# A change to a kernel

A Trainium2 kernel in raw Bass. Each change is traced through the code before it is run; then its result is given, and at the end why.

## The inputs

From the reference program:

~~~python
kernel_name = 'mk_gnn_preln_d4_gnn_r64_111ab1'
~~~

The reference program's inputs, by name, type and shape:

~~~text
x: float32 [100000, 64]
src: int32 [50000]
dst: int32 [50000]
edge_type_16: int32 [50000]
L0_gnn_weight: float32 [16, 64, 64]
L1_gnn_Wl: float32 [3, 64, 64]
L1_gnn_Wr: float32 [3, 64, 64]
L1_gnn_b: float32 [3, 64]
L2_gnn_weight1: float32 [64, 64]
L2_gnn_weight2: float32 [64, 64]
L3_gnn_Wl1: float32 [128, 64]
L3_gnn_bl1: float32 [128]
L3_gnn_Wr1: float32 [128, 64]
L3_gnn_br1: float32 [128]
L3_gnn_att1: float32 [4, 32]
L3_gnn_bias1: float32 [128]
L3_gnn_Wl2: float32 [64, 128]
L3_gnn_bl2: float32 [64]
L3_gnn_Wr2: float32 [64, 128]
L3_gnn_br2: float32 [64]
L3_gnn_att2: float32 [1, 64]
L3_gnn_bias2: float32 [64]
~~~

## The kernel

This version passes the check below. Parts that the changes do not touch are left out, as marked.

~~~python
from contextlib import ExitStack
import numpy as np
import concourse.bass as bass
from concourse import mybir
ALU = mybir.AluOpType
ACT = mybir.ActivationFunctionType
F32 = mybir.dt.float32
F16 = mybir.dt.float16
I32 = mybir.dt.int32
AX_X = mybir.AxisListType.X
P = 128
N = 100000
# ... lines 13 to 21 left out
GROUPS = C // G4
# ... lines 23 to 57 left out
def build_program(nc, x, src, dst, etype, w0, wl, wr, wb, w1, w2, gwl1, gbl1, gwr1, gbr1, gatt1, gbias1,
                  gwl2, gbl2, gwr2, gbr2, gatt2, gbias2, out):
    with ExitStack() as ctx:
# ... lines 61 to 94 left out
        G = sb("G", [P, 2, C * D])
        XB = sb("XB", [P, 2, C * D])
        HH = sb("HH", [P, 2, C * D2])
        R = sb("R", [P, 2, C * D2])
        O = sb("O", [P, 2, C * D2])
        PG = sb("PG", [P, 2, PC * D])
        AT = sb("AT", [P, 2, 512])
        SX = sb("SX", [P, 2, 1024])
        XC = sb("XC", [P, C * D])
# ... lines 104 to 178 left out
        s_turned, s_copied = sem("groups_transposed"), sem("transposed_copied")
# ... lines 180 to 183 left out
        s_scan = sem("chunk_scanned")
        s_patch, s_patched = sem("patch_rows_gathered"), sem("patch_rows_scattered")
        s_prep, s_lone = sem("prep_step"), sem("lone_xl2_stored")
        s_exp, s_elu = sem("exponentials_made"), sem("elu_made")
# ... lines 188 to 211 left out
        ALL = GROUPS * CHUNKS
        def edge_units(v):
            made = [("step0", v), ("back2", v - 3)], [("step1", v - 1), ("sum", v - 1), ("back1", v - 2)], [("step2", v - 2), ("back0", v - 1)]
            return [[(stage, u) for stage, u in part if 0 <= u < ALL] for part in made]
        EDGE_UNITS = [unit for v in range(ALL + 3) for part in edge_units(v) for unit in part]
# ... lines 217 to 248 left out
        IN_LAYERS = Nodes([t[0:NP_, 0:NW] for t in upper] + [spare[0:NP_, j * NW:(j + 1) * NW] for j in range(3)],
                          [SX[0:NP_, j, :] for j in range(2)],
# ... lines 251 to 253 left out
        IN_ATT2 = Nodes([flat[0][0:NP_, j * NW:(j + 1) * NW] for j in range(7)],
# ... lines 255 to 257 left out
                        [[SX[:, k, 0:NW4] for k in range(2)], [SX[:, k, 512:512 + NW4] for k in range(2)],
# ... lines 259 to 264 left out
        def node_units(v, first=EARLY_GROUPS, end=NGROUPS):
            made = [("turn", v), ("step0", v - 1), ("step1", v - 2), ("step2", v - 3), ("back", v - 4)]
            return [(stage, first + w) for stage, w in made if 0 <= w < end - first]
# ... lines 268 to 285 left out
        FEATS_AT_ONCE = 8
# ... lines 287 to 293 left out
        HOT_P = [SX[:].bitcast(F16)[:, b, 0:HOT_COLS * P].rearrange("p (j n) -> p j n", n=P) for b in range(2)]
# ... lines 295 to 297 left out
        MASKED = [SX[:].rearrange("p b n -> p (b n)"), EE[:, 6:, :].rearrange("p k t -> p (k t)")[:, 0:2048]]
        counts, before = {}, {}
# ... lines 300 to 305 left out
        for k, layer in enumerate(LAYERS):
            normed = k >= 2
            plan(layer, ld=TURNS * 16, res=normed * TURNS * 16, st=(1 + normed) * TURNS * 16, tot=TURNS * 16, gath=TURNS * 16 * G4,
                 scan=CHUNKS, ready=GROUPS * CHUNKS + 1, group=GROUPS * CHUNKS + 1, done=(CHUNKS + 2) * normed, ln=normed, carry=1,
                 patch=(2 + normed) * 16, patched=(1 + normed) * 16)
        plan("att1", ld=TURNS * 16, st=TURNS * 16, gath=TURNS * 16 * G4, ready=CHUNKS, group=GROUPS * CHUNKS, patch=16)
        plan("sum1", ld=TURNS * 16, st=TURNS * 16, scan=C * CHUNKS, ready=2 * ALL + 1, group=GROUPS * CHUNKS + 1, carry=1,
             patch=16, patched=32)
        plan("att2", ld=TURNS * 16, done=CHUNKS, patch=16)
        plan("sum2", ld=2 * TURNS * 16, st=TURNS * 16, ready=ALL, carry=1, patch=32, patched=16)
# ... lines 316 to 319 left out
        for name in ("att1", "soft1", "sum1", "sum1 patch", "att2", "soft2", "sum2", "sum2 patch"):
# ... lines 321 to 323 left out
        SUM_LAG = 2
# ... lines 325 to 329 left out
        ELU = [AT[:, 0, :], AT[:, 1, :], XC[:, 0:512], XC[:, 512:1024]]
        TURNED_IN = (0, 1, 4, 5)
# ... lines 332 to 353 left out
        def _(sp):
# ... lines 355 to 432 left out
            def products_out(phase):
                def wait(i, b):
                    sp.wait_ge(s_out, before[phase, "group"] + AHEAD + GROUPS * (i + 1))
# ... lines 436 to 454 left out
            def layer_program(k, layer):
# ... lines 456 to 467 left out
                def body(i, b, last_it, first=False, more=True):
# ... lines 469 to 473 left out
                    if more:
                        sp.wait_ge(s_copied, before[layer, "group"] + GROUPS * (i + 1))
                        right_in(i + 2, b)
                    if not normed:
                        sp.wait_ge(s_out, before[layer, "group"] + AHEAD + GROUPS * (i + 1))
# ... lines 479 to 538 left out
            def sums(i, it, b, more=True):
                sp.wait_ge(s_scan, before["sum1", "scan"] + C * (i + 1))
# ... lines 541 to 543 left out
                products_out("sum1")(i, b)
# ... lines 545 to 547 left out
            for b in range(2):
                sums(CHUNKS - 2 + b, TURNS - 1, b, more=False)
                sp.wait_ge(s_rows[b], 32 * (TURNS + 1))
                sp.wait_ge(s_st[b], before["sum1", "st"] + 16 * TURNS)
            barrier()
            patched("sum1", 2)
# ... lines 554 to 599 left out
        def _(pool):
# ... lines 601 to 644 left out
                    settle()
                    with pool.Fori(0, TURNS) as it:
                        for b in range(2):
                            step.reset()
                            w = 2 * it + b
                            step(pool.tensor_copy(w_record, record[:, bass.ds(w * (4 * C), 4 * C)]))
                            step(pool.tensor_copy(w_place, places[:, bass.ds(w * C, C)]))
                            for j in range(C):
                                pool.indirect_dma_start(sort_rows, bass.IndirectOffsetOnAxis(ap=w_place[:, j:j + 1], axis=0),
                                                        w_record[:, 4 * j:4 * j + 4], None, bounds_check=ROWS - 1,
                                                        oob_is_err=False).then_inc(s_place[b], 16)
                            pool.wait_ge(s_place[b], bit * (TURNS * 16 * C) + it * (16 * C) + 16 * C)
                            settle()
                    pool.dma_start(record, sort_rows.rearrange("(p t) k -> p (t k)", t=TILES)).then_inc(s_move, 16)
                    moved_in_pass(3)
                    pool.drain().then_inc(s_moved, 1)
                step.reset()
            pool.wait_ge(s_order, 1)
            def keep_rows(turn):
                b, to = turn % 2, (xsrc, xdst)[turn // PCHUNKS]
                pool.wait_ge(s_pg[b], 16 * PC * (turn // 2 + 1))
                pool.dma_start(chunk(to, turn % PCHUNKS, PC * D), PG[:, b, :]).then_inc(s_pst[b], 16)
            for turn in range(2 * PCHUNKS):
                b, idx = turn % 2, (srci, dsti)[turn // PCHUNKS]
                if turn >= 2:
                    pool.wait_ge(*kept_rows(turn - 2))
                for j in range(PC):
                    at = turn % PCHUNKS * PC + j
                    gather(PG[:, b, j * D:(j + 1) * D], x, idx[:, at:at + 1], N - 1, s_pg[b])
                    if j == PC // 2 and turn and turn - 1 not in SP_KEEPS:
                        keep_rows(turn - 1)
            keep_rows(2 * PCHUNKS - 1)
            for b in range(2):
                pool.wait_ge(*kept_rows(2 * PCHUNKS - 2 + b))
            pool.wait_ge(s_info, 16)
            def after(phase):
                pool.wait_ge(bar, 4 * BAR[phase])
            def scatter(of, table_, idx, bound, signal):
                return pool.indirect_dma_start(table_, bass.IndirectOffsetOnAxis(ap=idx, axis=0), of, None,
                                               bounds_check=bound, oob_is_err=False).then_inc(signal, 16)
            at_tail, to_tail, last_tail = colsi[:, IX_FTG:IX_FTG + 1], colsi[:, IX_FT:IX_FT + 1], colsi[:, IX_LAST:IX_LAST + 1]
            to_tail4, last_tail4 = colsi[:, IX_FT4:IX_FT4 + 1], colsi[:, IX_LAST4:IX_LAST4 + 1]
            pool.iota(EE[:, 3, :].bitcast(I32), pattern=[[1, TILES]], base=0, channel_multiplier=TILES).then_inc(s_rows_id, 1)
            gather(PG[:, 0, 0:2], node_info, colsi[:, IX_LASTQ:IX_LASTQ + 1], P * LOB * HI - 1, s_patch)
            for t in range(TILES):
                if t == TILES - 48:
                    after("prep")
                    gather(XB[:, 0, 0:D], by_row(resid[0]), at_tail, ROWS - 1, s_first)
                if t == TILES - 24:
                    pool.wait_ge(s_fnorm, 1)
                    scatter(O[:, 0, 0:D], states[0], to_tail, ROWS - 1, s_fput)
                    scatter(XB[:, 0, 0:D], by_row(resid[0]), to_tail, ROWS - 1, s_fput)
                gather(INFO[:, t, :], node_info, srcq[:, t:t + 1], P * LOB * HI - 1, s_infog if t < INFO_LEFT else s_info_left)
            pool.wait_ge(s_fput, 32)
            def gathers(phase, table_, idx, free):
                for i in range(CHUNKS):
                    b = i % 2
                    if i >= 2:
                        free(i, i // 2, b)
                    at = (i if phase in LAYERS else CHUNKS - 1 - i) * C
                    for j in range(C):
                        gather(G[:, b, j * D:(j + 1) * D], table_, idx[:, at + j:at + j + 1], table_.shape[0] - 1, s_g[b][j // G4])
            for k, layer in enumerate(LAYERS):
                normed = k >= 2
                after(layer)
                gathers(layer, states[k][0:2 * ROWS, :], srcq, lambda i, it, b: pool.wait_ge(s_scan, before[layer, "scan"] - 1 + i))
                after(layer + " patch")
                gather(R[:, 0, 0:D], by_row(total[k + 1]), at_tail, ROWS - 1, s_patch)
                gather(HH[:, 0, D:D2], states[k][0:2 * ROWS, :], at_tail, ROWS - 1, s_patch)
                if normed:
                    gather(XB[:, 0, 0:D], by_row(resid[k - 2]), at_tail, ROWS - 1, s_patch)
                    pool.wait_ge(s_done, before[layer, "done"] + CHUNKS + 2)
                else:
                    pool.wait_ge(s_out, before[layer, "group"] + AHEAD + GROUPS * CHUNKS + 1)
                if k < 3:
                    scatter(O[:, 0, 0:D], states[k + 1], to_tail, ROWS - 1, s_patched)
                else:
                    scatter(O[:, 0, 0:D], states[3], to_tail4, 3 * ROWS - 1, s_patched)
                if normed:
                    scatter(XB[:, 0, 0:D], by_row(resid[k - 1]), to_tail, ROWS - 1, s_patched)
# ... lines 725 to 730 stand in the diff
            scatter(O[:, 0, 0:D], states_l2, to_tail, ROWS - 1, s_patched)
            scatter(O[:, 0, C * D:C * D + D], by_row(table_r2), to_tail, ROWS - 1, s_patched)
            after("att2")
            gather(VB[:], by_row(table_r2), last_tail, ROWS - 1, s_patch)
            for i in range(CHUNKS):
                if i >= 4:
                    pool.wait_ge(s_kept_near[i % 4], 16 * (i // 4))
                at = (CHUNKS - 1 - i) * C
                for j in range(C):
                    gather(NEAR[i % 4][:, j * D:(j + 1) * D], states_l2, dsti[:, at + j:at + j + 1], ROWS, s_near[i % 4])
            after("sum2")
            for i in range(CHUNKS):
                b = i % 2
                for j in range(C):
                    if j % G4 == 0:
                        pool.wait_ge(s_ready, before["sum2", "ready"] + GROUPS * i + j // G4 + 1)
                    scatter(O[:, b, j * D:(j + 1) * D], out, dstq[:, i * C + j:i * C + j + 1], N - 1, s_sc[b])
            after("sum2 patch")
            gather(R[:, 0, 0:D], by_row(total_g2), at_tail, ROWS - 1, s_patch)
            gather(XB[:, 0, 0:D], by_row(resid[2]), at_tail, ROWS - 1, s_patch)
            pool.wait_ge(s_sm, SM_STEPS)
            scatter(O[:, 0, 0:D], out, colsi[:, IX_OUT:IX_OUT + 1], N - 1, s_patched)
            pool.wait_ge(s_patched, counts["patched"])
        @block.vector
        def _(dve):
            step = Chain(dve, chv)
            barrier = Barrier(dve)
            cast, tt, ts = dve.tensor_copy, dve.tensor_tensor, dve.tensor_scalar
            def col(k):
                return cols[:, k:k + 1]
            def coli(k):
                return colsi[:, k:k + 1]
            step(dve.memset(zeroh[:], 0.0))
            step(dve.memset(ones[:], 1.0))
            step(dve.memset(epsc[:], EPS))
            step(dve.memset(onec[:], 1.0))
            dve.wait_ge(s_const, 5)
            step(cast(iota_h[:], XC[:, 0:HI + 1].bitcast(I32)))
            step(cast(relc[:], XC[:, 0:RELS // 2].bitcast(I32)))
            step(ts(relc[0:D], relc[0:D], 2.0, None, ALU.mult))
            step(ts(relc[D:P], relc[D:P], 2.0, 1.0, ALU.mult, ALU.add))
            dve.wait_ge(s_dst, 16 * 3)
            step(cast(number, dsti[:]))
            step(dve.memset(few[:], -1.0))
            step(tt(one[:, 1:], number[:, 0:TILES - 1], number[:, 1:], ALU.is_gt))
            step(dve.memset(one[:, 0:1], 0.0))
            dve.tensor_reduce(few[:, 0:1], one, AX_X, ALU.max).then_inc(s_ends, 1)
            dve.wait_ge(s_met, 1)
            ends, out_of_order = all_sums[0:1, :], masked[0:1, :]
            step(cast(ends, PS[0:1, 7, 0:P]))
            step(dve.memset(out_of_order, 0.0))
            step(tt(out_of_order[:, 1:], ends[:, 0:P - 1], PS[0:1, 7, P + 1:2 * P], ALU.is_gt))
            step(tt(out_of_order, out_of_order, PS[0:1, 7, 2 * P:3 * P], ALU.max))
            step(dve.tensor_reduce(few[0:1, 2:3], out_of_order, AX_X, ALU.max))
            cast(few[0:1, 3:4].bitcast(I32), few[0:1, 2:3]).then_inc(s_asked, 1)
            dve.wait_ge(s_asked, SETUP_ASKS)
            disorder = dve.value_load(few[0:1, 3:4].bitcast(I32), min_val=0, max_val=1)
            step.reset()
            with dve.If(disorder > 0):
                dve.wait_ge(s_in, 16 * 6)
                dve.wait_ge(s_moved, 1)
                step(cast(number, as_int.bitcast(I32)))
                for k, of in enumerate((dsti[:], dsti[:], srci[:], tmp[:].bitcast(I32))):
                    step(cast(fields_of[:, k, :], of))
                step(dve.memset(place, 1.0))
                with dve.Fori(0, BITS) as bit:
                    step.reset()
                    key = fields_of[:, 0, :]
                    step(ts(as_int.bitcast(I32), key, 1, None, ALU.bitwise_and))
                    step(cast(one, as_int.bitcast(I32)))
                    step(ts(key, key, 1, None, ALU.logical_shift_right))
                    step(ts(as_int, one, -1.0, 1.0, ALU.mult, ALU.add))
                    step(dve.memset(place, 1.0))
                    step(dve.tensor_tensor_scan(out=zeros, data0=place, data1=as_int, initial=0.0, op0=ALU.mult, op1=ALU.add))
                    cast(few[:, 0:1], zeros[:, TILES - 1:TILES]).then_inc(s_asked, 1)
                    dve.wait_ge(s_moved, bit * PASS_ASKS + 2)
                    step(dve.memset(few[:, 6:7], 0.0))
                    step(dve.tensor_reduce(few[:, 1:2], all_sums, AX_X, ALU.add))
                    step(tt(masked, all_sums, before_me, ALU.mult))
                    step(dve.tensor_reduce(few[:, 2:3], masked, AX_X, ALU.add))
# ... lines 811 to 961 left out
            def scans(out_, in_, flags, initial, width, n=C, backward=False):
                order = slice(None, None, -1) if backward else slice(None)
# ... lines 964 to 967 left out
            def by_parts(out_, in0, in1, op, size=G4):
                n = out_.shape[1]
                for at in range(0, n, size):
                    some = slice(at, min(at + size, n))
                    last = tt(out_[:, some], in0[:, some], in1[:, some], op)
# ... lines 973 to 1081 left out
            def source_rows(some, part):
                tail_at, out_of_src = INFO[:, some, 0], INFO[:, some, 1]
                row, own, s_p, s_t, spare_, of_dst = tmp[:, some], EE[:, 3, some], SRC_P[:, some], SRC_T[:, some], EE[:, 10, some], EE[:, 2, some]
# ... lines 1085 to 1088 left out
                step(cast(srcq[:, some], row))
# ... lines 1090 to 1100 left out
                step(cast(srci[:, some], own))
                step(cast(of_dst, dsti[:, some]))
                step(ts(row, row, float(ROWS), None, ALU.min))
                step(cast(dsti[:, some], row))
                step(tt(of_dst, of_dst, tail[:, some], ALU.mult))
                step(dve.scalar_tensor_tensor(out=of_dst, in0=rest[:, some], scalar=FAR, in1=of_dst, op0=ALU.mult, op1=ALU.add))
                step(cast(dstq[:, some], of_dst))
                dve.wait_ge(s_deg_root, part + 1)
                step(dve.reciprocal(rs_src[:, some], rs_src[:, some]))
            dve.wait_ge(s_infog, 16 * INFO_LEFT)
            source_rows(slice(0, INFO_LEFT), 0)
            dve.wait_ge(s_info_left, 16 * (TILES - INFO_LEFT))
            source_rows(slice(INFO_LEFT, TILES), 1)
# ... lines 1114 to 1117 left out
            def operands(k, i, b, g):
                some = slice(g * G4, (g + 1) * G4)
                r, (left, right) = cut(R[:, b, 0:CD])[:, some], (half[:, some] for half in halves(b, C))
# ... lines 1121 to 1131 left out
            def new_states(k, layer, part, i, b, first, n):
                some, rows_ = slice(first, first + n), slice(first * D, (first + n) * D)
                total_, spread_, dev, inv, shift, diff = (t[:, some] for t in RLN)
                stats_ = RSTATS[:, some]
                at = RNORMS + (k - 2) * (CHUNKS + 1) + part
                dve.wait_ge(s_out, before[layer, "group"] + AHEAD + GROUPS * i + (first + n) // G4)
# ... lines 1138 to 1189 left out
            for k, layer in enumerate(LAYERS):
                normed = k >= 2
                def rows_of(i, it, b, between=None):
# ... lines 1193 to 1195 left out
                    for g in range(GROUPS):
                        dve.wait_ge(s_g[b][g], before[layer, "gath"] + 16 * G4 * (it + 1))
                        if k == 3:
                            some = cut(G[:, b, g * G4 * D:(g + 1) * G4 * D])
                            step(tt(some, some, over(rs_src[:, bass.ds(i * C + g * G4, G4)], D), ALU.mult))
# ... lines 1201 to 1262 left out
                if normed:
                    dve.wait_ge(s_out, before[layer, "group"] + AHEAD + GROUPS * CHUNKS + 1)
# ... lines 1265 to 1299 left out
                for h in range(heads):
                    step(dve.scalar_tensor_tensor(out=Z[:, h, :], in0=first_seg[:], scalar=tz[:, 6, h:h + 1], in1=Z[:, h, :], op0=ALU.mult, op1=ALU.add))
                if spread:
                    for h in range(heads):
                        step(dve.tensor_tensor_scan(out=Y[:, h, ::-1], data0=rest[:, ::-1], data1=Z[:, h, ::-1], initial=0.0, op0=ALU.mult, op1=ALU.max))
                    ts(tz[:, 7, 0:heads], Y[:, 0:heads, 0], col(FT_HAS), None, ALU.mult).then_inc(s_sm, 1)
                    dve.wait_ge(s_sm, at + 10)
                    step(cast(tz[:, 5, 0:heads], PS[:, 3, 0:heads]))
                    for h in range(heads):
                        step(dve.scalar_tensor_tensor(out=Y[:, h, :], in0=last_seg[:], scalar=tz[:, 5, h:h + 1], in1=Y[:, h, :], op0=ALU.mult, op1=ALU.max))
                    return
                step(ts(Z[:, 0:heads, :], Z[:, 0:heads, :], 1e-16, None, ALU.add))
                step(dve.reciprocal(Z[:, 0:heads, :], Z[:, 0:heads, :]))
                step(tt(Y[:, 0:heads, :], Z[:, 0:heads, :], first_tail[:].unsqueeze(1).broadcast_to([P, heads, TILES]), ALU.mult))
                step(dve.tensor_reduce(tz[:, 5, 0:heads], Y[:, 0:heads, :], AX_X, ALU.add))
            def back(i):
                return i * (-1) + (CHUNKS - 1)
            dve.wait_ge(s_patch, before["att1", "patch"] + 16)
            step(cast(HH[:, 1, D:D2], VB[:]))
            def spread(phase, i, it, b, to, initial):
                dve.wait_ge(s_ld[b], before[phase, "ld"] + 16 * (it + 1))
                at = bass.ds(back(i) * C, C)
                step(by_parts(cut(XB[:, b, :]), cut(XB[:, b, :]), over(tail[:, at], D), ALU.mult))
                step(cast(st[:, 0, :], rest[:, at]))
                return scans(to, cut(XB[:, b, :]), st[:, 0, :], initial, D, backward=True)
            def operands1(i, it, b):
                step.reset()
                spread("att1", i, it, b, halves(b, C)[1], HH[:, 1 - b, D:D2]).then_inc(s_ready, 1)
                dve.wait_ge(s_ready, before["att1", "ready"] + 1 + i)
                step(dve.memset(col(SCR), 0.0))
            def scores1(i, it, b):
                dve.wait_ge(s_st[b], before["att1", "st"] + 16 * it)
                step(dve.memset(col(SCR), 0.0))
                for g in range(GROUPS):
                    k = (g + b * GROUPS) % 2
                    at = before["att1", "group"] + GROUPS * i + g
                    dve.wait_ge(s_sums, GROUPS * i + g + 1)
                    dve.scalar_tensor_tensor(out=SX[:, k, 0:512], in0=SX[:, k, 0:512], scalar=0.2, in1=SX[:, k, 0:512],
                                             op0=ALU.mult, op1=ALU.max).then_inc(s_leaky, 1)
                    dve.wait_ge(s_mult, at + 1 + AHEAD)
                    tt(cut(O[:, b, g * 512:(g + 1) * 512], D2), cut(PS[:, 6 + k, :], D2), bl1b[:].unsqueeze(1).broadcast_to([P, G4, D2]),
                       ALU.add).then_inc(s_out, 1)
                dve.wait_ge(s_scored, GROUPS * i + GROUPS)
                step(cast(Ea[:, :, bass.ds(back(i) * C, C)].rearrange("p h j -> p j h"), cut(PS[:, 2 + b, 0:C * HEADS], HEADS)))
            operands1(0, 0, 0)
            with dve.Fori(0, TURNS - 1) as it:
                operands1(2 * it + 1, it, 1)
                scores1(2 * it, it, 0)
                operands1(2 * it + 2, it + 1, 0)
                scores1(2 * it + 1, it, 1)
            operands1(CHUNKS - 1, TURNS - 1, 1)
            scores1(CHUNKS - 2, TURNS - 1, 0)
            scores1(CHUNKS - 1, TURNS - 1, 1)
            step.reset()
            barrier()
            softmax(HEADS, Ea, Eb, Ec, 0, spread=True)
            barrier()
            def weights(i, k):
                some, z = Ea[:, :, i * C:(i + 1) * C], Eb[:, :, i * C:(i + 1) * C]
                if 3 * i + k:
                    dve.wait_ge(s_rscaled, ALPHAS_BEFORE + 3 * i + k)
                if k == 0:
                    made = ts(z, z, 1e-16, None, ALU.add)
                elif k == 1:
                    made = dve.reciprocal(z, z)
                else:
                    made = tt(some, some, z, ALU.mult)
                made.then_inc(s_rscaled, 1)
            def weigh(n, half):
                i, g = divmod(n, GROUPS)
                b, first = i % 2, g * G4 + half * (G4 // 2)
                if g == 0 and half == 0:
                    dve.wait_ge(s_rscaled, ALPHAS_BEFORE + 3 * (i + 1))
                    dve.wait_ge(s_ld[b], before["sum1", "ld"] + 16 * (i // 2 + 1))
                rows_ = head_rows(XL[b][:, first * D2:(first + G4 // 2) * D2])
                share = Ea[:, :, i * C + first:i * C + first + G4 // 2].rearrange("p h j -> p j h").unsqueeze(3).broadcast_to(
                    [P, G4 // 2, HEADS, D2 // HEADS])
                tt(rows_, rows_, share, ALU.mult).then_inc(s_ready, 1)
            def sum_row(n, q):
                i, g = divmod(n, GROUPS)
# ... lines 1380 to 1385 stand in the diff
                    dve.wait_ge(s_scan, before["sum1", "scan"] + i * C + j)
# ... lines 1387 to 1420 stand in the diff
                step(dve.memset(REST[k], 0.0))
            dve.nop().then_inc(s_rest, 1)
            step(cast(by_feature(HH[:, 0, 0:CD])[:, :, 0], VB[:]))
            def node_slot(at):
                for j in slots_at(at):
                    k = EARLY + j
                    if j >= 1 and k - 1 < NCHUNKS:
                        node_scale(k - 1)
                    if k < NCHUNKS:
                        node_stats(k)
                    if j >= NLAG:
                        node_add(k - NLAG)
            def scores2(i, b):
                step.reset()
                one, two = HH[:, 0, 0:CD], HH[:, 1, 0:CD]
                at = slice((CHUNKS - 1 - i) * C, (CHUNKS - i) * C)
                dve.wait_ge(s_ld[b], before["att2", "ld"] + 16 * (i // 2 + 1))
                turned = by_feature(XC[:])
                step(by_parts(turned, XB[:, b, :].rearrange("p (t f) -> p f t", f=D), tail[:, at].unsqueeze(1).broadcast_to([P, D, C]), ALU.mult, FEATS_AT_ONCE))
                step(dve.scalar_tensor_tensor(out=turned[:, :, C - 1], in0=by_feature(one)[:, :, 0], scalar=rest[:, at.stop - 1:at.stop],
                                              in1=turned[:, :, C - 1], op0=ALU.mult, op1=ALU.add))
                node_slot(4 * i)
                dve.wait_ge(s_rest, i + 2)
                flags = REST[i % 2].rearrange("p f t -> p (f t)")
                for f in range(0, CD, FEATS_AT_ONCE * C):
                    some = slice(f, f + FEATS_AT_ONCE * C)
                    last = dve.tensor_tensor_scan(out=one[:, some][:, ::-1], data0=flags[:, some][:, ::-1], data1=XC[:, some][:, ::-1], initial=0.0,
                                                  op0=ALU.mult, op1=ALU.add)
                last.then_inc(s_scan2, 1)
                node_slot(4 * i + 1)
                dve.wait_ge(s_near[i % 4], 16 * C * (i // 4 + 1))
                step(dve.memset(col(SCR), 0.0))
                dve.wait_ge(s_scan2, i + 1)
                step(by_parts(cut(two), cut(NEAR[i % 4]), one.rearrange("p (f t) -> p t f", t=C), ALU.add))
                for g in range(GROUPS):
                    some = two[:, g * G4 * D:(g + 1) * G4 * D]
                    last = dve.scalar_tensor_tensor(out=some, in0=some, scalar=0.2, in1=some, op0=ALU.mult, op1=ALU.max)
                step(last)
                node_slot(4 * i + 2)
                step(by_parts(cut(two), cut(two), attb2[:].unsqueeze(1).broadcast_to([P, C, D]), ALU.mult))
                dve.tensor_reduce(Eb[:, 0, at], cut(two), AX_X, ALU.add).then_inc(s_done, 1)
                node_slot(4 * i + 3)
            for i in range(CHUNKS):
                scores2(i, i % 2)
            step.reset()
            barrier()
            softmax(1, Eb, Ea, Ec, SM_SECOND)
            barrier()
            def result(r, o, xb, n, inverse):
                step(by_parts(cut(o), cut(r), inverse, ALU.mult))
                step(by_parts(cut(o), cut(o), bias2b[:].unsqueeze(1).broadcast_to([P, n, D]), ALU.add))
                return by_parts(cut(o), cut(o), cut(xb), ALU.add)
            def weighted2(i, it, b, first=False):
                step.reset()
                dve.wait_ge(s_ld[b], before["sum2", "ld"] + 32 * (it + 1))
                if not first:
                    dve.wait_ge(s_st[b], before["sum2", "st"] + 16 * it)
                    dve.wait_ge(s_sc[b], it * (16 * C))
                step(dve.memset(col(SCR), 0.0))
                for g in range(GROUPS):
                    rows_, at = slice(g * G4 * D, (g + 1) * G4 * D), bass.ds(i * C + g * G4, G4)
                    some = cut(G[:, b, rows_])
                    step(tt(some, some, over(Eb[:, 0, at], D), ALU.mult))
                    for j in range(g * G4, (g + 1) * G4):
                        row_before = R[:, b, (j - 1) * D:j * D] if j else R[:, 1 - b, CD - D:CD]
                        step(dve.scalar_tensor_tensor(out=R[:, b, j * D:(j + 1) * D], in0=row_before, scalar=same[:, bass.ds(i * C + j, 1)],
                                                      in1=G[:, b, j * D:(j + 1) * D], op0=ALU.mult, op1=ALU.add))
                    result(R[:, b, rows_], O[:, b, rows_], XB[:, b, rows_], G4, over(Ec[:, 0, at], D)).then_inc(s_ready, 1)
            for b in range(2):
                weighted2(b, 0, b, first=True)
            paired(dve, TURNS, weighted2, start=1)
            step.reset()
            barrier()
            dve.wait_ge(s_patch, before["sum2", "patch"] + 32)
            dve.wait_ge(s_carry, before["sum2", "carry"] + 1)
            step(tt(R[:, 0, 0:D], R[:, 0, 0:D], PS[:, 3, 0:D], ALU.add))
            result(R[:, 0, 0:D], O[:, 0, 0:D], XB[:, 0, 0:D], 1, over(tz[:, 5, 0:1], D)).then_inc(s_sm, 1)
            barrier()
        @block.tensor
        def _(pe):
# ... lines 1501 to 1591 left out
            for v in range(ALL + 3):
                if v + 1 < ALL:
# ... lines 1594 to 1597 left out
                if v < ALL:
# ... lines 1599 to 1601 left out
                if v < ALL:
# ... lines 1603 to 1612 left out
            def turn(phase, i, b, g, n=G4, freed=None):
                if phase in LAYERS or phase == "sum1":
# ... lines 1615 to 1619 left out
                if 2 <= g < GROUPS:
                    pe.wait_ge(*(freed(i, g - 2) if freed else (s_copied, before[phase, "group"] + GROUPS * i + g - 1)))
# ... lines 1622 to 1624 left out
                last.then_inc(s_turned, 1)
            def multiply(phase, i, b, g, weights, bias, width, n=G4, to_bank=None, ready=None):
                k = (g + b * GROUPS) % 2
                at = before[phase, "group"] + GROUPS * i + g
                if ready is None:
                    pe.wait_ge(s_copied, before[phase, "group"] + GROUPS * i + g + 1)
# ... lines 1631 to 1677 left out
            for k, layer in enumerate(LAYERS):
# ... lines 1679 to 1683 left out
                made = products(layer, *how, beside=early_nodes if k >= 2 else None)
                def counted(i, it, b):
# ... lines 1686 to 1690 left out
                    made(i, it, b)
# ... lines 1692 to 1695 left out
                else:
                    for i in range(CHUNKS):
                        made(i, i // 2, i % 2)
# ... lines 1699 to 1705 left out
            def sums1(i, b, g):
                k = (g + b * GROUPS) % 2
                at = before["att1", "group"] + GROUPS * i + g
# ... lines 1709 to 1715 left out
            def scored1(i, b, g):
                k = (g + b * GROUPS) % 2
                pe.wait_ge(s_leaky, GROUPS * i + g + 1)
                for q in range(G4):
                    at = (g * G4 + q) * HEADS
                    last = pe.matmul(PS[:, 2 + b, at:at + HEADS], SX[:, k, q * P:(q + 1) * P], ATTD[:], start=True, stop=True,
# ... lines 1722 to 1751 left out
            def turn1(n, rows_, width=G4):
                if n >= 4:
                    pe.wait_ge(s_exp, n - 3)
                for q in range(width):
                    last = pe.transpose(PS[:, TURNED_IN[n % 4], q * P:(q + 1) * P], rows_[:, q * D2:(q + 1) * D2], ident[:])
                last.then_inc(s_turned, 1)
            def multiply1(n, width=G4):
                k = n % 2
                pe.wait_ge(s_elu, n + 1 + AHEAD)
                pe.wait_ge(s_out, before["sum1", "group"] + n + 1)
                for q in range(width):
                    pe.matmul(PS[:, 6 + k, q * D2:(q + 1) * D2], ELU[n % 4][:, q * P:(q + 1) * P], WG2[:], start=q == 0, stop=False,
# ... lines 1764 to 1766 left out
            for n in range(ALL + 2):
                if n < ALL:
                    i, g = divmod(n, GROUPS)
                    pe.wait_ge(s_scan, before["sum1", "scan"] + G4 * (n + 1))
# ... lines 1771 to 1775 left out
            pe.wait_ge(s_ready, before["sum1", "ready"] + 2 * ALL + 1)
            turn1(ALL, HH[:, 0, 0:D2], 1)
            multiply1(ALL, 1)
# ... lines 1779 to 1789 left out
        def _(act):
# ... lines 1791 to 1895 left out
            for v in range(GROUPS * (CHUNKS + 2)):
                if v + 1 < ALL:
# ... lines 1898 to 1904 left out
                if v < ALL:
# ... lines 1906 to 1913 left out
            for part, some in enumerate((slice(0, INFO_LEFT), slice(INFO_LEFT, TILES))):
                act.wait_ge(s_deg_in, part + 1)
                act.activation(rs_src[:, some], INFO[:, some, 1], ACT.Sqrt).then_inc(s_deg_root, 1)
            barrier()
            def copy(phase, i, b, g, n=G4):
                k = (g + b * GROUPS) % 2
                at = before[phase, "group"] + GROUPS * i + g
                act.wait_ge(s_turned, at + 1)
                act.wait_ge(s_mult, at + 1)
                act.copy(AT[:, k, 0:n * P], PS[:, 4 + k, 0:n * P]).then_inc(s_copied, 1)
            def multiplied(phase, i, g):
                act.wait_ge(s_mult, before[phase, "group"] + GROUPS * i + g + 1 + AHEAD)
# ... lines 1926 to 2047 left out
            def score_sums(phase, i, b, g):
# ... lines 2049 to 2052 left out
                act.activation(SX[:, k, 0:512], PS[:, k, :], ACT.Identity, bias=blc[:, 0:1]).then_inc(s_sums, 1)
            def scores1(i, it, b):
                def left(g):
                    act.wait_ge(s_g[b][g], before["att1", "gath"] + 16 * G4 * (it + 1))
                    some = slice(g * G4, (g + 1) * G4)
                    act.copy(cut(HH[:, b, :], D2)[:, some, 0:D], cut(G[:, b, :])[:, some]).then_inc(s_left, 1)
# ... lines 2059 to 2071 left out
            def exponential(n, width=G4):
                some, turned_ = slice(0, width * P), PS[:, TURNED_IN[n % 4], 0:width * P]
                act.wait_ge(s_turned, before["sum1", "group"] + n + 1)
                if n >= 4:
                    act.wait_ge(s_mult, before["sum1", "group"] + AHEAD + n - 3)
                act.activation(ELU[n % 4][:, some], turned_, ACT.Relu, bias=bias1c[:])
                act.wait_ge(s_elu, n + 1)
                act.activation(SX[:, n % 2, some], turned_, ACT.Exp, bias=bias1c[:]).then_inc(s_exp, 1)
            def second_operands(n, width=G4):
# ... lines 2081 to 2084 left out
                act.wait_ge(s_mult, before["sum1", "group"] + n + 1 + AHEAD)
# ... lines 2086 to 2089 left out
            for n in range(ALL + 2):
                if n < ALL:
# ... lines 2092 to 2095 left out
            exponential(ALL, 1)
            second_operands(ALL, 1)
# ... lines 2098 to 2142 left out
~~~

## The check

Each version is built for the chip and then run in the instruction-level simulator with its race detector on. The run must end, and the outputs must be finite and agree with the reference within bounds. A version can fail by a data race, a semaphore race, a deadlock, NaN or inf, wrong values, a read of memory that it has not written, or a refusal by the build. The simulator fills memory that was never written with NaN and refuses most reads of bytes that still belong to an earlier tile.

## Change 1, to the kernel above

~~~diff
--- before.py
+++ after.py
@@ -725,6 +725,12 @@
             after("att1")
             gather(VB[:], states[3], last_tail4, 3 * ROWS - 1, s_patch)
             gathers("att1", states[3], srci, lambda i, it, b: pool.wait_ge(s_left, GROUPS * (i - 1)))
+            after("soft1")
+            for n in range(ALL):
+                pool.wait_ge(s_exp, n + 1)
+                exps = SX[:, n % 2, 0:512]
+                step(pool.tensor_scalar(exps, exps, 1.0, None, ALU.min))
+                pool.tensor_tensor(ELU[n % 4], ELU[n % 4], exps, ALU.add).then_inc(s_elu, 1)
             after("sum1 patch")
             gather(HH[:, 0, 0:D2], by_row(total_g1, D2), at_tail, ROWS - 1, s_patch)
             pool.wait_ge(s_out, before["sum1", "group"] + AHEAD + GROUPS * CHUNKS + 1)
@@ -1380,6 +1386,7 @@
                 b, j = i % 2, g * G4 + q
                 if j == 0 and i >= 2:
                     dve.wait_ge(s_st[b], before["sum1", "st"] + 16 * (i // 2))
+                    dve.wait_ge(s_turned, before["sum1", "group"] + GROUPS * (i - 1))
                 if q % 2 == 0:
                     dve.wait_ge(s_ready, before["sum1", "ready"] + 2 * n + q // 2 + 1)
                 if i + j:
@@ -1387,34 +1394,27 @@
                 row_before = R[:, b, (j - 1) * D2:j * D2] if j else R[:, 1 - b, (C - 1) * D2:]
                 dve.scalar_tensor_tensor(out=R[:, b, j * D2:(j + 1) * D2], in0=row_before, scalar=same[:, i * C + j:i * C + j + 1],
                                          in1=XL[b][:, j * D2:(j + 1) * D2], op0=ALU.mult, op1=ALU.add).then_inc(s_scan, 1)
-            def elu(n, some):
-                dve.wait_ge(s_exp, n + 1)
-                return dve.scalar_tensor_tensor(out=ELU[n % 4][:, some], in0=SX[:, n % 2, some], scalar=1.0, in1=ELU[n % 4][:, some],
-                                                op0=ALU.min, op1=ALU.add)
             dve.sem_inc(s_elu, AHEAD)
             for k in range(3):
                 weights(0, k)
             for half in range(2):
                 weigh(0, half)
-            for n in range(ALL + SUM_LAG):
+            for n in range(ALL):
                 i, g = divmod(n, GROUPS)
                 for q in range(G4):
-                    if n < ALL:
-                        sum_row(n, q)
-                    if q < 2 and n + 1 < ALL:
-                        weigh(n + 1, q)
+                    sum_row(n, q)
+                    if q % 2 == 0 and n + 1 < ALL:
+                        weigh(n + 1, q // 2)
                     if q == 1 and 1 <= g <= 3 and i + 1 < CHUNKS:
                         weights(i + 1, g - 1)
-                    if q >= 2 and n >= SUM_LAG:
-                        made = elu(n - SUM_LAG, slice((q - 2) * 256, (q - 1) * 256))
-                        if q == 3:
-                            made.then_inc(s_elu, 1)
             step.reset()
             barrier()
             dve.wait_ge(s_patch, before["sum1", "patch"] + 16)
             dve.wait_ge(s_carry, before["sum1", "carry"] + 1)
             tt(HH[:, 0, 0:D2], HH[:, 0, 0:D2], PS[:, 3, 0:D2], ALU.add).then_inc(s_ready, 1)
-            elu(ALL, slice(0, P)).then_inc(s_elu, 1)
+            dve.wait_ge(s_exp, ALL + 1)
+            dve.scalar_tensor_tensor(out=ELU[ALL % 4][:, 0:P], in0=SX[:, ALL % 2, 0:P], scalar=1.0, in1=ELU[ALL % 4][:, 0:P],
+                                     op0=ALU.min, op1=ALU.add).then_inc(s_elu, 1)
             barrier()
             dve.wait_ge(s_patch, before["att2", "patch"] + 16)
             for k in range(2):
~~~

### Trace

1. The hunks, in order.
- Pool: adds `after("soft1")` and a loop over `ALL` groups. It waits on `s_exp`, clamps `SX[:, n % 2, 0:512]` in place, adds it into `ELU[n % 4]` (halves of `AT` and slices of `XC`), and increments `s_elu`.
- Vector `sum_row`: adds a wait on `s_turned` at the first row of each chunk from `i >= 2`, before `R[:, b]` is overwritten.
- Vector: removes `elu(n, some)`, with its `s_exp` waits and `s_elu` increments.
- Vector loop: range shrinks from `ALL + SUM_LAG` to `ALL`; `weigh(n + 1, half)` moves from q = 0, 1 to q = 0, 2.
- Vector tail: the patch group's ELU is written out inline, with `s_exp >= ALL + 1` and one `s_elu` increment.

2. Legality of the new Pool instructions. `SX`, `AT` and `XC` come from `sb(...)`, so both are SBUF operands. The Trainium skill's GPSIMD page forbids PSUM to this engine; the PSUM bank `turned_` is still read by ScalarE alone. `SX[:].bitcast(F16)` elsewhere indicates a 4-byte base type. The call forms match the vector ones: `tensor_scalar(out, in, 1.0, None, op)` and `tensor_tensor(out, a, b, op)`. Shapes agree: `exps` is [128, 512] and each `ELU` entry is 512 wide. No new buffer is allocated. This closes.

3. Arithmetic. Before: `min(SX, 1) + ELU`, in two halves of 256. After: the same minimum stored in `SX`, then the same sum over 512 columns. Does anyone need the unclamped exponentials later? `exponential(n + 2)` overwrites that slot, and the printed reader is only the ELU. The values match.

4. Does the add see the clamped data? Pool cores do not order each other, but each core here reads its own partitions. Beyond that, the clamp goes through `step`. What `Chain` does is left out, but its use shows the wait follows the instruction: `step(pool.tensor_copy(w_place, ...))` is followed directly by an indirect DMA that reads `w_place`, and on the vector engine an unstepped `cast(few[0:1, 3:4]...)` reads the result of the step before it. The tensor_tensor therefore starts after the clamp has landed. The state of the Pool chain before the conditional block lies in omitted lines; the printed end of that block resets it.

5. The producer side for n = 0. ScalarE: `act.activation(ELU[0], turned_, ACT.Relu)`, then `act.wait_ge(s_elu, 1)`, then Exp into `SX[:, 0]` with `.then_inc(s_exp, 1)`. Pool waits `s_exp >= 1`. The Relu is earlier on the same strict FIFO; issue order alone is not completion order in general, but the signalled instruction is the later activation of the same pipeline and the reader sees exactly the signal that the old vector reader saw. `ELU[0]` and `SX[:, 0]` are written before the Pool read.

6. Slot reuse. For a middle n, say 10, ScalarE waits `s_mult` to base + AHEAD + 7, which is the product of group 6, before it rewrites `ELU[2]`. That product followed `pe.wait_ge(s_elu, 6 + 1 + AHEAD)`, so Pool had finished group 6. For `SX[:, 0]`, ScalarE waits `s_elu >= 11`. The preload is AHEAD, whose value is left out; the bound on the number of finished ELUs is unchanged. Pool increments only on its last access of group n, after the clamp's write has landed, so each count still means the slot's last user is done.

7. `s_elu` now has two incrementing engines. Could a wait be met by different increments? The vector engine's `sem_inc(s_elu, AHEAD)` comes first: Pool's first increment needs `s_exp >= 1`, which needs ScalarE past `s_elu >= 1`, which only the preload can satisfy. At the tail, the vector increment needs `s_exp >= ALL + 1`, thus `exponential(ALL, 1)`, thus `turn1(ALL)`. That transpose follows TensorE's whole loop `range(ALL + 2)`, whose length says the products trail by up to two groups and include group ALL - 1. That product waits `s_elu >= ALL + AHEAD`, so all Pool increments are in. The increments are totally ordered.

8. What the removed waits protected. The old vector ELU waited `s_exp` for group n - 2, which implied the transposes of `R` were done before the rows were reused. Now the new wait must do it. At i = 2 it asks base + GROUPS: chunk 0 fully transposed, and `R[:, 0]` of chunk 0 is what is overwritten. At i = 3 it asks base + 2*GROUPS, chunk 1. At i = CHUNKS - 1 it asks (CHUNKS - 2)*GROUPS, covering chunk CHUNKS - 3, the same half. `exponential` uses the identical base, `before["sum1", "group"] + n + 1`, so the constant is right. The store that reads `R` remains covered by `s_st`.

9. Can the new wait deadlock? Vector at chunk i has already scanned chunks up to i - 1. TensorE's last transpose of chunk i - 2 needs scans of that chunk and `s_exp` of four groups earlier; those need ScalarE, Pool and older products. In its loop Pool waits on other engines only through `s_exp`. None of these needs a row of chunk i. Stores and loads on SP for chunk i - 2 wait on `s_scan` and `s_out` of that chunk, also behind.

10. The moved `weigh`. At q = 0 of the last group of a chunk, `weigh(n + 1, 0)` waits on `s_rscaled` for all three `weights(i + 1, .)`. They are emitted at g = 1, 2, 3 with q = 1. With GROUPS = 4 the third would come after the wait and lock up, but the old loop also called `weigh(n + 1, 0)` at q = 0 and ran, so GROUPS exceeds 4 and the third is emitted in an earlier group. `weigh(n + 1, 1)` at q = 2 still precedes `sum_row(n + 1, 2)`, which waits for `2 * (n + 1) + 2`. Increments of `s_ready` remain in program order: halves 0, then 1. This closes.

11. Where Pool sits. Formerly it was idle between the att1 gathers and `after("sum1 patch")`. The new loop ends when group ALL - 1 is added, which the four-engine barrier before the patch already needs through TensorE. `after` only waits (`pool.wait_ge(bar, ...)`), and the phase name "soft1" is in the printed list. The later gather into `HH[:, 0, 0:D2]` keeps its own barrier wait.

12. The tail. Vector waits `s_exp >= ALL + 1`, then reads `SX[:, ALL % 2, 0:P]` and `ELU[ALL % 4][:, 0:P]`, both written by `exponential(ALL, 1)`. Pool's earlier accesses to those slots are ordered by step 7. `multiply1(ALL, 1)` waits `ALL + 1 + AHEAD`, and AHEAD + ALL + 1 increments exist. The count is exact.

13. Weighing. No fault was met. The riskiest new access is the overwrite of `R` by `sum_row` without the former ELU wait, closed by `dve.wait_ge(s_turned, before["sum1", "group"] + GROUPS * (i - 1))`. The remaining doubt is the omitted state of Pool's chain and the mixed increments on `s_elu`, which the printed waits order. The forecast is a pass.

Verdict before the run: it passes the check (chance of passing: 86 in 100).

### Result

The version passed the check. It also gave the right result on a Trainium2 chip.

## Why change 1 passed

A near version failed with a data race:

~~~text
RaceCondition: Single-core race (core 0)
WRITE(R) without proper synchronization with prior op READ(R) which is PE instruction #11640, but this WRITE is only synchronized with PE instructions through #11639.
Prior Instruction I-39437 :  PE Matmult wait:S[chunk_scanned]>=60 out=[dt.float32@PS_set:[[4096, 128], [1, 128]]] in=[dt.float32@ident_set:[[128, 128], [1, 128]], dt.float32@R_set:[[7168, 128], [1, 128]]] start_tensor_calc=True stop_tensor_calc=True is_transpose=True tile_size=(128, 128) tile_position=(0, 0) 
[cut]
~~~

From that version to this one:

~~~diff
--- before.py
+++ after.py
@@ -1387,4 +1387,5 @@
                 if j == 0 and i >= 2:
                     dve.wait_ge(s_st[b], before["sum1", "st"] + 16 * (i // 2))
+                    dve.wait_ge(s_turned, before["sum1", "group"] + GROUPS * (i - 1))
                 if q % 2 == 0:
                     dve.wait_ge(s_ready, before["sum1", "ready"] + 2 * n + q // 2 + 1)
~~~

The easiest place to break was the reuse of `R` by `sum_row`. TensorE transposes the rows of `R`, and two chunks later the vector engine overwrites the same half. In the kernel before the change the vector engine itself ran `elu(n - SUM_LAG, ...)`, whose `dve.wait_ge(s_exp, n + 1)` could be met only after ScalarE had read the transposed group, so that wait also ordered the overwrite after the transposes. Moving the ELU to Pool took it off the vector queue.

What keeps the order now is `dve.wait_ge(s_turned, before["sum1", "group"] + GROUPS * (i - 1))`. At i = 2 it asks for GROUPS groups, all of chunk 0, whose rows lie in the half about to be overwritten; at general i it covers chunk i - 2.

The near version differs only by lacking this line, and its message names the pair: WRITE(R) against READ(R) by PE instruction #11640, an `is_transpose=True` matmul waiting `S[chunk_scanned]>=60`, with the write synchronized only through #11639. The store's `s_st` wait did not order that read. The deciding rule, that one compute engine's overwrite of what another reads must be ordered behind the last read, by the last reader's signal or by one that follows from it (here `s_turned`, before the change `s_exp`), comes from the message and the code. The version with the line, which is change 1, also gave the right result on the chip.

The trace in hindsight. The forecast was right, and step 8 decided it: it saw that the removed `s_exp` waits had protected `R` and recounted the new wait. One true statement there lacks its support: "implied the transposes of `R` were done" holds through ScalarE's `act.wait_ge(s_turned, ...)` in `exponential`, a chain the step did not quote. Step 9 says "None of these needs a row of chunk i" of ScalarE, Pool and the older products, and then that SP's waits are "also behind"; both rest partly on left-out lines. Step 4 leaned on the unprinted `Chain`, step 7 inferred from the length of `range(ALL + 2)` that the last product is inside the loop, and step 10 inferred that GROUPS exceeds 4 from the old loop running. The pass settles the simulator's side of the chain and `s_elu` doubts; the chip run adds one right result.

To carry over. When work moves from one engine to another, list each wait that leaves the old queue and check which later overwrites on that queue it ordered; here the ELU's `s_exp` wait had also guarded `R` against TensorE's transposes.
